# A change to a kernel

A Trainium2 kernel in raw Bass. Each change is traced through the code before it is run; then its result is given, and at the end why.

## The inputs

The reference program's inputs, by name, type and shape:

~~~text
L0_attn_u: float32 [4, 1024, 256]
L0_attn_Wq: float32 [256, 256]
L0_attn_bq: float32 [256]
L0_attn_Wk: float32 [256, 256]
L0_attn_bk: float32 [256]
L0_attn_Wv: float32 [256, 256]
L0_attn_bv: float32 [256]
L0_attn_ssm_k_kernel: float32 [256, 512]
L0_attn_ssm_k_D: float32 [256]
L0_attn_ssm_kernel: float32 [32, 512]
L0_attn_D: float32 [32]
L0_attn_Wo: float32 [256, 256]
L0_attn_bo: float32 [256]
L0_ffn_Wr: float32 [256, 8]
L0_ffn_W1: float32 [8, 256, 1024]
L0_ffn_W2: float32 [8, 1024, 256]
L0_c: float32 [4, 256]
L0_wmod: float32 [256, 1536]
~~~

## The kernel

This version passes the check below. Parts that the changes do not touch are left out, as marked.

~~~python
from contextlib import ExitStack, contextmanager
import numpy as np
import concourse.bass as bass
from concourse import mybir
ALU = mybir.AluOpType
ACT = mybir.ActivationFunctionType
AX = mybir.AxisListType
F32 = mybir.dt.float32
I32 = mybir.dt.int32
U32 = mybir.dt.uint32
F32R = mybir.dt.float32r
P = 128
B, L, D = 4, 1024, 256
TB = L // P
TILES = B * TB
DC = D // P
NJ = 8
HEADS = D // NJ
TAPS = 512
HALF = TAPS
FREQS = 2 * HALF
JT = FREQS // P
JR = JT // 2
JP = JT // 2
CT = HALF // P
BY_PARITY = (*range(0, CT, 2), *range(1, CT, 2))
OFFS = TAPS // P + 1
TOEP = OFFS * P
PAD = P + TAPS + P
E, F, TOPK = 8, 1024, 2
TOKENS = B * L
CAP = -(-TOKENS * TOPK * 5 // (4 * E))
SLOTS = E * CAP
FC = F // P
GROUP = 256
GT = GROUP // P
GROUPS = CAP // GROUP
PAIRS = (E - 2) // 2
FIRST, PAIR, LAST = range(GROUPS), range(GROUPS, 3 * GROUPS), range(GROUPS, 2 * GROUPS)
PIECE = 512
PIECES = 2 * DC * F // PIECE
PASSES = ((0, 0), (0, 1), (1, 0))
ROUNDS = 5
BITS = 30
MODS = 6
SA, CA, GA, SB, CB, GB = range(MODS)
EPS = 1e-5
BANK = 512
ARENA = 27648
SPLIT = 176
def constants():
# ... lines 52 to 59 left out
    return {
# ... lines 61 to 66 left out
        "digit_int": np.tile((4 ** np.arange(BITS // 2 - 1, -1, -1)[:, None] * np.arange(1, 4)).ravel().astype(np.int32), (P, 1)),
        "digit_unit": np.tile((4.0 ** np.arange(BITS // 2 - 1, -1, -1)).astype(np.float32), (P, 1)),
        "expert_id": np.tile(np.arange(E, dtype=np.float32), (P, 1)),
# ... lines 70 to 72 left out
class Chain:
    def __init__(self, eng, sem):
        self.eng, self.sem, self.base, self.n = eng, sem, 0, 0
    def link(self, instruction):
        self.n += 1
        instruction.then_inc(self.sem, 1)
        self.eng.wait_ge(self.sem, self.base + self.n)
    @contextmanager
    def loop(self, times, per):
        start = self.base + self.n
        with self.eng.Fori(0, times) as i:
            self.base, self.n = i * per + start, 0
            yield i
            assert self.n == per, (self.n, per)
        self.base, self.n = start + times * per, 0
def adaln_block(nc, u, w_qkv, b_all, k_taps, kD, ssm, sD, w_out, Wr, W1, W2, cT, wmod, K, out):
    with ExitStack() as ctx:
        def sb(name, shape, dt=F32):
            return ctx.enter_context(nc.sbuf_tensor(name, shape, dt))
        def sem(name):
            return ctx.enter_context(nc.semaphore(name))
        qkv = sb("qkv", [P, TILES, 3 * D])
        arena = sb("arena", [P, ARENA])
        arena_at = nc.sbuf_base - 4 * ARENA
        ps = ctx.enter_context(nc.psum_tensor("ps", [P, 8, BANK], F32))
        def parts(name, start, shape):
            size = int(np.prod(shape[1:]))
            return [nc.alloc_sbuf_tensor_at(f"{name}_{part}", shape, F32R, offset=arena_at + 4 * (start + size * i))
                    for i, part in enumerate(("high", "low"))]
        def region(start, size):
            return arena[:, start:start + size]
        R1, R2, FT, IT, KK0, WO0, WQ0, MA0, BI0, T0 = (
# ... lines 105 to 109 left out
        mod_row = region(MA0 + PAD, 4 * D)
        kD_row = region(MA0 + PAD + 4 * D, D)
        clamp_a = region(T0 + 3072, D)
        clamp_b = region(T0 + 3328, D)
        x_buf = [region(R1 + 2048 * i, 2048).rearrange("p (t d) -> p t d", t=TB) for i in range(2)]
        hT_buf = [region(R2 + 2048 * i, 2048).rearrange("p (c t) -> p c t", c=DC) for i in range(2)]
        wqkvT = region(WQ0, 1536).rearrange("p (c n) -> p c n", c=DC)
        woT = region(WO0, 512).rearrange("p (c n) -> p c n", c=DC)
        bias = region(BI0, 1024)
# ... lines 119 to 128 left out
        toep_raw = [region(WQ0 + TOEP * i, TOEP) for i in range(2)]
# ... lines 130 to 168 left out
        modT = sb("modT", [P, 4, DC, B])
# ... lines 170 to 188 left out
        before = sb("before", [P, 1])
# ... lines 190 to 192 left out
        mod_dram = nc.dram_tensor("mod_scratch", [B, 4 * D], F32)
        ssm_dram = nc.dram_tensor("ssm_scratch", [HEADS, PAD], F32)
        xe_dram = nc.dram_tensor("xe_scratch", [SLOTS + TOKENS, D], F32)
        ye_dram = nc.dram_tensor("ye_scratch", [SLOTS, D], F32)
        stage_done = [sem(f"stage{k}_done") for k in range(8)]
        chain_v, chain_s, chain_g = sem("vector_chain"), sem("scalar_chain"), sem("gpsimd_chain")
        consts_in, c_in, w_qkv_in, kk_in, kD_in, ssm_in, wmod_in, bias_in, dft_in, idft_in = (
            sem(n) for n in ("consts_in", "c_in", "w_qkv_in", "kk_in", "kD_in", "ssm_in", "wmod_in",
                             "bias_in", "dft_in", "idft_in"))
        eps_set, exp_c, siluT_ready, modT_psum, modT_ready, mod_psum, mod_read, mod_ready, mod_out = (
            sem(n) for n in ("eps_set", "exp_c", "siluT_ready", "modT_psum", "modT_ready", "mod_psum", "mod_read",
                             "mod_ready", "mod_out"))
        ident_in = sem("ident_in")
        kkT_ready, kk_spec_psum, ssm_ready, ssm_out = (
            sem(n) for n in ("kkT_ready",
                             "kk_spec_psum", "ssm_ready", "ssm_out"))
        kk_copied, kk_spec_ready = sem("kk_copied"), sem("kk_spec_ready")
        x_in = [sem(f"x_in{i}") for i in range(2)]
        var_ready, std_ready, x_shift_ready, h_ready, hT_psum, hT_ready, qkv_psum, qkv_ready = (
            sem(n) for n in ("var_ready", "std_ready", "x_shift_ready", "h_ready", "hT_psum", "hT_ready", "qkv_psum",
                             "qkv_ready"))
        spec_psum, spec_ready, parity_used, conv_psum, conv_ready, k_turned = (
            sem(n) for n in ("spec_psum", "spec_ready", "parity_used", "conv_psum", "conv_ready", "k_turned"))
        fold_ready = [sem(f"fold_ready{parity}") for parity in range(2)]
        toep_in = [sem(f"toep_in{i}") for i in range(2)]
# ... lines 218 to 242 left out
        def rows_of(b, lo, hi):
            return tile_view[:, :, bass.ds(b, 1), lo:hi].rearrange("p t o n -> p t (o n)")
        def mod_of(table, b, m, shape):
            return table[:, bass.ds(b, 1), m, :].to_broadcast(shape)
        ALL = [P, TB, D]
        HALF_ROW = TB // 2
        u_tiles = u.rearrange("b (t p) d -> b p t d", p=P)
        out_tiles = out.rearrange("b (t p) d -> b p t d", p=P)
        def stage_end(eng, k):
            eng.drain().then_inc(stage_done[k], 1)
            eng.wait_ge(stage_done[k], 5)
        def backwards(v):
            last = v[:, v.shape[1] - 1:v.shape[1]]
            return bass.AP(last.tensor, last.offset, [last.ap[0], [-1, v.shape[1]]])
        kv_flat = [region(R1 + 2048 * i, 2048) for i in range(2)]
        def parity_tiles(v, parity):
            return v.rearrange("p (j o) h e -> p o j h e", o=2)[:, parity]
# ... lines 260 to 262 left out
        def join_parities(engine, dst, src, part, e):
            even, odd = (parity_tiles(src[:, part, :, e], o) for o in range(2))
            mid = part.start + JR // 2
            engine.tensor_tensor(dst[:, part.start:mid, :, e], even, odd, ALU.add)
            return engine.tensor_tensor(dst[:, mid:part.stop, :, e], even, odd, ALU.subtract)
        def spectral_product(eng, engine, link, b, e, width):
# ... lines 269 to 287 left out
            for parity, op in enumerate((ALU.add, ALU.subtract)):
# ... lines 289 to 294 left out
                eng.sem_inc(fold_ready[parity], 1)
        def w_piece(q, part, piece):
            table = (w1_parts if piece < PIECES // 2 else w2_parts)[q][part]
            start = PIECE * (piece % (PIECES // 2))
            return table[:, start:start + PIECE].rearrange("p (s f) -> p s f", f=D)
        def raw_piece(q, piece):
            return w_raw[q][:, 2 * piece:2 * piece + 2]
        block = ctx.enter_context(nc.Block())
        @block.sync
        def _(sp):
            sp.dma_start(c_sb[:], cT.rearrange("(c p) b -> p c b", p=P)).then_inc(c_in, 16)
            for dc in range(DC):
                sp.dma_start(wmod_sb[dc], wmod[dc * P:(dc + 1) * P, :]).then_inc(wmod_in, 16)
            sp.dma_start(x_buf[0], u_tiles[0]).then_inc(x_in[0], 16)
            sp.dma_start(ident[:], K["ident"]).then_inc(ident_in, 16)
            sp.dma_start(kkT.rearrange("p (c o) e -> p c (o e)", o=2),
                         k_taps.rearrange("(c p o) e -> p c (o e)", p=P, o=2)).then_inc(kk_in, 16)
            sp.dma_start(dft, K["dft"].rearrange("(c p) m -> p c m", p=P)).then_inc(dft_in, 16)
            sp.dma_start(x_buf[1], u_tiles[1]).then_inc(x_in[1], 16)
            sp.dma_start(wqkvT, w_qkv.rearrange("(c p) n -> p c n", p=P)).then_inc(w_qkv_in, 16)
            sp.dma_start(bias, b_all.to_broadcast([P, 4 * D])).then_inc(bias_in, 16)
            sp.wait_ge(ssm_ready, 2)
            sp.dma_start(ssm_dram[:, :], ssm_pad[0:HEADS, :]).then_inc(ssm_out, 16)
            sp.dma_start(idft, K["idft"].rearrange("(j p) t -> p j t", p=P)).then_inc(idft_in, 16)
            for dst, name in ((sign, "sign"), (group_ones, "group_ones"),
                              (group_before, "group_before"), (digit_int, "digit_int"),
                              (digit_unit, "digit_unit"), (expert_id, "expert_id"),
                              (slot_base, "slot_base"), (trash_slot, "trash_slot")):
                sp.dma_start(dst[:], K[name]).then_inc(consts_in, 16)
            sp.dma_start(woT, w_out.rearrange("(c p) n -> p c n", p=P)).then_inc(consts_in, 16)
            sp.dma_start(wr_sb[:], Wr.rearrange("(c p) e -> p c e", p=P)).then_inc(consts_in, 16)
            for b in range(2, B):
                sp.wait_ge(hT_psum, 4 * (b - 1))
                sp.dma_start(x_buf[b % 2], u_tiles[b]).then_inc(x_in[b % 2], 16)
            sp.wait_ge(mod_ready, 1)
            sp.dma_start(mod_dram[:, :], mod_row[0:B, :]).then_inc(mod_out, 16)
            sp.wait_ge(ssm_out, 16)
            sp.wait_ge(mod_out, 16)
            sp.wait_ge(consts_in, 160)
            sp.wait_ge(idft_in, 16)
            stage_end(sp, 0)
            with sp.Fori(0, B) as b:
                for parity in range(2):
                    sp.wait_ge(conv_ready, CT * b + CT + (parity + 1) * CT // 2)
                    for half in range(2):
                        dst = tile_view[parity::2, half::2, bass.ds(b, 1), 2 * D:3 * D].rearrange("p t o n -> p t (o n)")
                        sp.dma_start(dst, k_stage[half * P // 2:(half + 1) * P // 2, parity::2]).then_inc(k_turned, 16)
            sp.wait_ge(k_turned, 64 * (B + 1))
            stage_end(sp, 1)
            for h in range(HEADS):
                if h >= 2:
                    sp.wait_ge(toep_low, h - 1)
                shifted = bass.AP(ssm_dram, h * PAD, [[1, P], [1, TOEP]])
                sp.dma_start(toep_raw[h % 2], shifted).then_inc(toep_in[h % 2], 16)
                if h == 1:
                    for b in range(B):
                        sp.dma_start(mod_d[:, b].rearrange("p m d -> p (m d)"),
                                     mod_dram[b:b + 1, :].to_broadcast([P, 4 * D])).then_inc(mod_d_in, 16)
                    sp.wait_ge(zero_set, 1)
# ... lines 354 to 368 left out
            def load_weights(e, q):
                for c in range(DC):
                    sp.dma_start(w_raw[q][:, 4 * c:4 * c + 4],
                                 w1_rows[bass.ds(e, 1), :, c].rearrange("o p s f -> (o p) s f")).then_inc(w_in[q], 16)
                sp.dma_start(w_raw[q][:, 8:16],
                             w2_rows[bass.ds(e, 1)].rearrange("o p c n -> (o p) c n")).then_inc(w_in[q], 16)
            def load_rows(n, s):
                sp.wait_ge(xeT_psum, n + 1)
                sp.dma_start(xe[s], xe_rows[bass.ds(n, 1)].rearrange("o p t d -> (o p) t d")).then_inc(xe_in[s], 16)
            def store_rows(n, s):
                sp.wait_ge(ye_ready, n + 1)
                sp.dma_start(ye_rows[bass.ds(n, 1)].rearrange("o p t d -> (o p) t d"), y_sb[s]).then_inc(ye_out[s], 16)
            def groups(pair, ks):
                for k in ks:
                    e, n = pair * 2 + k // GROUPS, pair * 2 * GROUPS + k
                    if ks is PAIR and k % GROUPS == 0:
                        sp.wait_ge(w_low, PIECES * e)
                        load_weights(e + 1, (k // GROUPS + 1) % 2)
                    if ks is FIRST and k + 2 == GROUPS:
                        sp.wait_ge(rows_out[1], 16 * TILES)
                    if ks is not LAST or k + 2 < 2 * GROUPS:
                        load_rows(n + 2, k % 2)
                    store_rows(n, k % 2)
# ... lines 392 to 401 left out
            for b in range(B):
                for half in range(2):
                    sp.wait_ge(out_ready, 2 * b + half + 1)
                    tiles = slice(half * HALF_ROW, (half + 1) * HALF_ROW)
                    sp.dma_start(out_tiles[b, :, tiles], tile_view[:, tiles, b, 0:D]).then_inc(out_stored, 16)
            sp.wait_ge(out_stored, 16 * 2 * B)
        @block.gpsimd
        def _(pool):
# ... lines 410 to 414 left out
            pool.wait_ge(ssm_in, 32)
            nc.gpsimd.tensor_tensor(ssm_pad[0:HEADS, TOEP - 1:TOEP], ssm_pad[0:HEADS, TOEP - 1:TOEP], sD_sb[:],
                                    ALU.add).then_inc(ssm_ready, 2)
            stage_end(pool, 0)
            pool.wait_ge(kk_spec_ready, 1)
            for b in range(B):
                spectral_product(pool, nc.gpsimd, chain.link, b, slice(SPLIT, D), D - SPLIT)
            stage_end(pool, 1)
            nc.gpsimd.memset(zero, 0.0).then_inc(zero_set, 1)
            with pool.Fori(0, HEADS // 2) as hh:
                for s in range(2):
                    h = hh * 2 + s
                    pool.wait_ge(toep_high, h + 1)
                    nc.gpsimd.tensor_tensor(toep_parts[s][1][:], backwards(toep_raw[s]), toep_parts[s][0][:].bitcast(F32),
                                            ALU.subtract).then_inc(toep_low, 1)
                    for g in range(4):
                        pool.wait_ge(kv_high, 4 * h + g + 1)
                        quarter = slice(512 * g, 512 * g + 512)
                        nc.gpsimd.tensor_tensor(kv_parts[s][1][:, quarter], kv_flat[s][:, quarter],
                                                kv_parts[s][0][:, quarter].bitcast(F32), ALU.subtract).then_inc(kv_low, 1)
            stage_end(pool, 2)
            def prepare_row(b):
                s = b % 2
                if b >= 2:
                    pool.wait_ge(x2_ready, b - 1)
                nc.gpsimd.tensor_tensor(wo_gated[s], woT, mod_d[:, b, 0:1, :].to_broadcast([P, DC, D]), ALU.mult).then_inc(wo_ready, 1)
                nc.gpsimd.tensor_tensor(bo_gated[s], bias[:, 3 * D:4 * D], mod_d[:, b, 0, :], ALU.mult).then_inc(wo_ready, 1)
                pool.wait_ge(wo_ready, 2 * b + 2)
                pool.wait_ge(x_again_in[s], 16 * (b // 2 + 1))
                nc.gpsimd.tensor_tensor(x_again[s], x_again[s], bo_gated[s].unsqueeze(1).to_broadcast(ALL), ALU.add).then_inc(x_ready, 1)
            pool.wait_ge(mod_d_in, 16 * B)
            prepare_row(0)
            prepare_row(1)
            def shift_rows(b):
                pool.wait_ge(scaled2, b + 1)
                h2 = rows_of(b, 2 * D, 3 * D)
                nc.gpsimd.tensor_tensor(h2, h2, mod_d[:, b, 1:2, :].to_broadcast(ALL), ALU.add).then_inc(h2_ready, 1)
            for b in range(B):
                if b + 2 < B:
# ... lines 454 to 458 left out
            def weights_low(e, q, pieces):
                for piece in pieces:
                    pool.wait_ge(w_high, PIECES * e + piece + 1)
                    nc.gpsimd.tensor_tensor(w_piece(q, 1, piece), raw_piece(q, piece), w_piece(q, 0, piece).bitcast(F32),
                                            ALU.subtract).then_inc(w_low, 1)
            for e in range(2):
                weights_low(e, e, range(PIECES))
            pool.wait_ge(xe_zeroed, 160)
            pool.wait_ge(h2_ready, B)
            for r in range(2):
                pool.wait_ge(to_slot_ready, r + 1)
                for tile in range(TILES):
                    nc.gpsimd.indirect_dma_start(
                        xe_dram[:, :], bass.IndirectOffsetOnAxis(ap=to_slot[r][:, tile:tile + 1], axis=0),
                        qkv[:, tile, 2 * D:3 * D], None).then_inc(rows_out[r], 16)
                if r == 0:
                    stage_end(pool, 4)
# ... lines 476 to 478 left out
            def gather(r, tile, source, signal):
                nc.gpsimd.indirect_dma_start(
                    qkv[:, tile, 2 * D * (1 - r):2 * D * (1 - r) + D], None, source,
                    bass.IndirectOffsetOnAxis(ap=from_slot[r][:, tile:tile + 1], axis=0)).then_inc(signal, 16)
# ... lines 483 to 495 left out
            for b in range(B):
                pool.wait_ge(low_rows_in[b], 16 * TB)
                for half in range(2):
                    pool.wait_ge(high_rows_in[b][half], 16 * HALF_ROW)
        @block.scalar
        def _(act):
            def copy(dst, src):
                return nc.scalar.activation(dst, src, ACT.Copy)
            act.wait_ge(c_in, 16)
            nc.scalar.activation(c_exp[:], c_sb[:], ACT.Exp, scale=-1.0).then_inc(exp_c, 1)
            act.wait_ge(eps_set, 1)
            def normalize_x(b):
                x = x_buf[b % 2]
                act.wait_ge(var_ready, b + 1)
                nc.scalar.activation(std[:], mean_var[:, :, 1], ACT.Sqrt, bias=eps[:]).then_inc(std_ready, 1)
                act.wait_ge(x_shift_ready, b + 1)
                for t in range(TB):
                    last = nc.scalar.activation(x[:, t, :], x[:, t, :], ACT.Identity,
                                                scale=std[:, t:t + 1], bias=shift[:, t:t + 1])
                last.then_inc(h_ready, 1)
            def h_turned(b):
                for g in range(4):
                    half, dc = g // 2, g % 2
                    act.wait_ge(hT_psum, 4 * b + g + 1)
                    nc.scalar.activation(hT_buf[b % 2][:, dc, half * BANK:(half + 1) * BANK], ps[:, g], ACT.Identity,
                                         scale=modT[:, 2, dc, b:b + 1], bias=modT[:, 0, dc, b:b + 1]).then_inc(hT_ready, 1)
            normalize_x(0)
            for half in range(2):
                act.wait_ge(kk_spec_psum, half + 1)
                nc.scalar.activation(kk_parity[:, 1024 * half:1024 * half + 1024],
                                     ps[:, 4 + 2 * half:6 + 2 * half].rearrange("p a n -> p (a n)"),
                                     ACT.Copy, scale=1.0 / HALF).then_inc(kk_copied, 1)
            act.wait_ge(modT_ready, 2)
            for b in range(B):
                h_turned(b)
                if b + 1 < B:
                    normalize_x(b + 1)
            stage_end(act, 0)
            def spec_out(b):
                for j in range(JT):
                    act.wait_ge(spec_psum, JT * b + j + 1)
                    if j == 0:
                        act.wait_ge(parity_used, 2 * b + 2)
                    copy(parity_spec[:, j].rearrange("p h e -> p (h e)"), ps[:, j % 4]).then_inc(spec_ready, 1)
            def conv_out(b):
                for i, c in enumerate(BY_PARITY):
                    act.wait_ge(conv_psum, CT * b + i + 1)
                    if i == 0:
                        act.wait_ge(k_turned, 64 * b + 64)
                    copy(k_stage[:, c::CT], ps[:, 4 + c].rearrange("p (h e) -> p h e", h=2)).then_inc(conv_ready, 1)
            spec_out(0)
            spec_out(1)
# ... lines 548 to 553 left out
            with act.Fori(0, HEADS // 2) as hh:
                for s in range(2):
                    h = hh * 2 + s
                    act.wait_ge(toep_in[s], 16 * hh + 16)
                    act.wait_ge(mix_psum, 4 * h + 1)
                    copy(toep_parts[s][0][:], backwards(toep_raw[s])).then_inc(toep_high, 1)
                    for g in range(4):
                        act.wait_ge(kv_ready, 4 * h + g + 1)
# ... lines 562 to 564 left out
            def y_turned(b):
                for g in range(4):
                    act.wait_ge(yT_psum, 4 * b + g + 1)
                    copy(yT[:, g // 2, (g % 2) * BANK:(g % 2 + 1) * BANK], ps[:, 4 + g % 2]).then_inc(yT_ready, 1)
            def normalize(b):
                act.wait_ge(var2_ready, b + 1)
                nc.scalar.activation(std[:], mean_var[:, :, 1], ACT.Sqrt, bias=eps[:]).then_inc(std2_ready, 1)
                act.wait_ge(shift_ready, b + 1)
                for t in range(TB):
                    last = nc.scalar.activation(tile_view[:, t, b, 2 * D:3 * D], tile_view[:, t, b, D:2 * D], ACT.Identity,
                                                scale=std[:, t:t + 1], bias=shift[:, t:t + 1])
                last.then_inc(norm2_ready, 1)
            def h2_turned(b):
                for g in range(4):
                    dc = g // 2
                    act.wait_ge(h2T_psum, 4 * b + g + 1)
                    nc.scalar.activation(h2T[:, dc, (g % 2) * BANK:(g % 2 + 1) * BANK], ps[:, 6 + g % 2], ACT.Identity,
                                         scale=modT[:, 3, dc, b:b + 1], bias=modT[:, 1, dc, b:b + 1]).then_inc(h2T_ready, 1)
# ... lines 583 to 594 left out
            def weights_high(e, q, pieces):
                for piece in pieces:
                    copy(w_piece(q, 0, piece), raw_piece(q, piece)).then_inc(w_high, 1)
# ... lines 598 to 601 left out
            def weight_rows(b):
                act.wait_ge(low_rows_in[b], 16 * TB)
                for t in range(TB):
                    tile = t * B + b
                    row = qkv[:, tile, 2 * D:3 * D]
                    last = nc.scalar.activation(row, row, ACT.Copy, scale=weight[0][:, tile:tile + 1])
                last.then_inc(weighted, 1)
# ... lines 609 to 632 left out
        def _(dve):
            chain = Chain(dve, chain_v)
            link = chain.link
            def tt(o, a, b_, op):
                return nc.vector.tensor_tensor(o, a, b_, op)
            def tile_stats(b, t):
                return nc.vector.bn_stats(stats[:, t, :], x_buf[b % 2][:, t, :])
            def row_stats(b):
                dve.wait_ge(x_in[b % 2], 16 * (b // 2 + 1))
                for t in range(TB):
                    last = tile_stats(b, t)
                link(last)
            def finish_stats(b):
                if b >= 1:
                    dve.wait_ge(h_ready, b)
                for t in range(TB):
                    last = nc.vector.bn_aggr(mean_var[:, t, :], stats[:, t, :])
                last.then_inc(var_ready, 1)
                dve.wait_ge(std_ready, b + 1)
                link(nc.vector.reciprocal(std[:], std[:]))
                dve.wait_ge(var_ready, b + 1)
                nc.vector.scalar_tensor_tensor(shift[:], mean_var[:, :, 0], -1.0, std[:], ALU.mult, ALU.mult).then_inc(x_shift_ready, 1)
                dve.wait_ge(x_shift_ready, b + 1)
            def qkv_out(b):
                for t in range(TB):
                    dve.wait_ge(qkv_psum, TB * b + t + 1)
                    bank = 4 + 2 * (t % 2)
                    tt(qkv[:, t * B + b, :], ps[:, bank:bank + 2].rearrange("p a n -> p (a n)")[:, 0:3 * D], bias[:, 0:3 * D],
                       ALU.add).then_inc(qkv_ready, 1)
                    if b + 2 < B:
                        if t == 0:
                            dve.wait_ge(x_in[b % 2], 16 * (b // 2 + 2))
                        last = tile_stats(b + 2, t)
                if b + 2 < B:
                    link(last)
# ... lines 668 to 680 left out
            link(nc.vector.reciprocal(c_exp[:], c_exp[:]))
            tt(siluT[:], c_sb[:], c_exp[:], ALU.mult).then_inc(siluT_ready, 1)
            dve.wait_ge(modT_psum, 1)
            nc.vector.tensor_copy(modT[:, 0:2], modT_ps[:, 0:2]).then_inc(modT_ready, 1)
            nc.vector.tensor_scalar_add(modT[:, 2:4], modT_ps[:, 2:4], 1.0).then_inc(modT_ready, 1)
            row_stats(0)
            finish_stats(0)
            dve.wait_ge(kk_in, 16)
            dve.wait_ge(kD_in, 16)
            tt(kkT[0:1, 0, :], kkT[0:1, 0, :], kD_row[0:1, :], ALU.add).then_inc(kkT_ready, 1)
            dve.wait_ge(mod_psum, 2)
            nc.vector.tensor_copy(mod_row[0:B, :], ps[0:B, 1:3].rearrange("p a n -> p (a n)")).then_inc(mod_read, 1)
            dve.wait_ge(mod_read, 1)
            row_stats(1)
            finish_stats(1)
            v = mod_row[0:B, 2 * D:3 * D]
            link(nc.vector.tensor_scalar_add(v, v, 1.0))
            for m in (GA - 2, GB - 2):
                v = mod_row[0:B, m * D:(m + 1) * D]
                link(nc.vector.tensor_scalar(clamp_b[0:B, :], v, -1.0, None, ALU.mult))
                nc.vector.tensor_scalar(clamp_a[0:B, :], v, 0.0, 2.0, ALU.is_ge, ALU.mult)
                link(tt(clamp_b[0:B, :], clamp_b[0:B, :], v, ALU.max))
                nc.vector.tensor_scalar_max(clamp_b[0:B, :], clamp_b[0:B, :], 0.25)
                link(nc.vector.tensor_scalar_add(clamp_a[0:B, :], clamp_a[0:B, :], -1.0))
                last = tt(v, clamp_a[0:B, :], clamp_b[0:B, :], ALU.mult)
                if m == GA - 2:
                    link(last)
            last.then_inc(mod_ready, 1)
            dve.wait_ge(bias_in, 16)
            for b in range(B):
                qkv_out(b)
                if b + 2 < B:
                    finish_stats(b + 2)
            stage_end(dve, 0)
            for part in (real, imag):
                last = join_parities(nc.vector, kk_view, kk_parity_view, part, slice(0, D))
            link(last)
# ... lines 718 to 721 left out
            def products(h, s):
                for g in range(4):
                    tiles = slice(8 * g, 8 * g + 8)
                    k_i = qkv[:, tiles, bass.ds(h * NJ + 2 * D, NJ)].unsqueeze(3).to_broadcast([P, 8, NJ, NJ])
                    v_j = qkv[:, tiles, bass.ds(h * NJ + D, NJ)].unsqueeze(2).to_broadcast([P, 8, NJ, NJ])
                    tt(kv_buf[s][:, tiles], k_i, v_j, ALU.mult).then_inc(kv_ready, 1)
            def gate_and_sum(h, s):
                for g in range(4):
                    tiles = slice(8 * g, 8 * g + 8)
                    q_i = qkv[:, tiles, bass.ds(h * NJ, NJ)].unsqueeze(3).to_broadcast([P, 8, NJ, NJ])
                    dve.wait_ge(mix_psum, 4 * h + g + 6)
                    tt(qy[g], ps[:, 4 * s + g].rearrange("p (t i j) -> p t i j", t=8, i=NJ), q_i,
                       ALU.mult).then_inc(mix_read, 1)
                    dve.wait_ge(mix_read, 4 * h + g + 1 + 8)
                    dve.sem_inc(waited, 1)
                    nc.vector.tensor_reduce(qkv[:, tiles, bass.ds(h * NJ, NJ)],
                                            qy[g].rearrange("p t i j -> p t j i"), AX.X, ALU.add)
# ... lines 739 to 766 left out
            def scale_rows(b):
                dve.wait_ge(h2T_psum, 4 * b + 4)
                h2 = rows_of(b, 2 * D, 3 * D)
                tt(h2, h2, mod_d[:, b, 2:3, :].to_broadcast(ALL), ALU.mult).then_inc(scaled2, 1)
            def logits_out(b):
                dve.wait_ge(logit_psum, b + 1)
                dst = logits.rearrange("p (t b) e -> p t b e", b=B)[:, :, b, :]
                nc.vector.tensor_copy(dst, ps[:, 6, 0:TB * E].rearrange("p (t e) -> p t e", t=TB)).then_inc(logit_ready, 1)
# ... lines 775 to 784 left out
            TE = [P, TILES, E]
# ... lines 786 to 810 left out
            def chunked(v, r):
                return v.rearrange("p (q r b) e -> p r q b e", r=2, b=B)[:, r]
# ... lines 813 to 865 left out
            def add_low_rows(b):
                dve.wait_ge(weighted, b + 1)
                rows, x2 = rows_of(b, 2 * D, 3 * D), rows_of(b, D, 2 * D)
                link(tt(rows, rows, mod_of(mod_d, b, 3, ALL), ALU.mult))
                link(tt(x2, x2, rows, ALU.add))
# ... lines 871 to 893 left out
            for b in range(B):
                for half in range(2):
# ... lines 896 to 903 left out
                    rows = tile_view[:, tiles, b, 0:D]
                    tt(rows, rows, tile_view[:, tiles, b, D:2 * D], ALU.add).then_inc(out_ready, 1)
        @block.tensor
        def _(pe):
# ... lines 908 to 921 left out
            def h_transposes(b):
                pe.wait_ge(h_ready, b + 1)
                for g in range(4):
                    half, dc = g // 2, g % 2
                    if b >= 1:
                        pe.wait_ge(hT_ready, 4 * (b - 1) + g + 1)
                    for t in range(4):
                        last = transpose(ps[:, g, t * P:(t + 1) * P],
                                         x_buf[b % 2][:, half * 4 + t, dc * P:(dc + 1) * P], ident[:])
                    last.then_inc(hT_psum, 1)
            def qkv_products(b, half):
                pe.wait_ge(hT_ready, 4 * b + 2 * half + 2)
                for tb in range(half * TB // 2, (half + 1) * TB // 2):
                    bank = 4 + 2 * (tb % 2)
                    if b >= 1 or tb >= 2:
                        pe.wait_ge(qkv_ready, TB * b + tb - 1)
                    elif b == 0:
                        pe.wait_ge(kk_copied, tb + 1)
                    in_order = slice(tb * P, (tb + 1) * P)
                    every_other = slice(tb // 2 * 2 * P + tb % 2, tb // 2 * 2 * P + 2 * P, 2)
                    for lo, hi, times in ((0, 512, in_order), (512, 768, every_other)):
                        for dc in range(DC):
                            last = mm(ps[:, bank + lo // BANK, 0:hi - lo], hT_buf[b % 2][:, dc, times],
                                      wqkvT[:, dc, lo:hi], start=dc == 0, stop=dc == DC - 1)
                    last.then_inc(qkv_psum, 1)
            pe.wait_ge(ident_in, 16)
            pe.wait_ge(modT_ready, 2)
            pe.wait_ge(mod_read, 1)
            pe.wait_ge(dft_in, 16)
# ... lines 951 to 956 left out
                if j % 2:
                    last.then_inc(kk_spec_psum, 1)
            h_transposes(0)
            pe.wait_ge(w_qkv_in, 16)
            for b in range(B):
                qkv_products(b, 0)
                if b + 1 < B:
# ... lines 964 to 967 left out
            def forward(b, groups=range(JT)):
                for n in groups:
                    j, parity = n // 2, n % 2
                    pe.wait_ge(spec_ready, JT * b + n + 1)
                    for c in range(parity, CT, 2):
                        halves = tile_view[:, c::CT, bass.ds(b, 1), 2 * D:3 * D].rearrange("p h o n -> p h (o n)")
                        last = mm(ps[:, n % 4].rearrange("p (h e) -> p h e", h=2), dft[:, c, j * P:(j + 1) * P], halves,
                                  start=c == parity, stop=c == CT - 2 + parity)
                    last.then_inc(spec_psum, 1)
            def inverse(b):
                for i, c in enumerate(BY_PARITY):
                    if i % 2 == 0:
                        pe.wait_ge(fold_ready[i // 2], 2 * b + 2)
                    pe.wait_ge(conv_ready, CT * b + i + 1)
                    for j in range(JP):
                        last = mm(ps[:, 4 + c], idft[:, j, c * P:(c + 1) * P], folded_prod[:, c % 2 * JP + j].rearrange("p h e -> p (h e)"),
                                  start=j == 0, stop=j == JP - 1)
                    last.then_inc(conv_psum, 1)
# ... lines 986 to 1015 left out
            def y_transposes(b):
                for g in range(4):
                    if g >= 2:
                        pe.wait_ge(yT_ready, 4 * b + g - 1)
                    for t in range(4):
                        tb = (g % 2) * 4 + t
                        last = transpose(ps[:, 4 + g % 2, t * P:(t + 1) * P],
                                         tile_view[:, tb, b, (g // 2) * P:(g // 2 + 1) * P], ident[:])
                    last.then_inc(yT_psum, 1)
            def attention_out(b):
                pe.wait_ge(yT_ready, 4 * b + 4)
                pe.wait_ge(wo_ready, 2 * b + 1)
                if b >= 1:
                    pe.wait_ge(x2_ready, b)
                for tb in range(TB):
                    for cc in range(DC):
                        last = mm(ps[:, tb // 2, (tb % 2) * D:(tb % 2 + 1) * D], yT[:, cc, tb * P:(tb + 1) * P],
                                  wo_gated[b % 2][:, cc, :], start=cc == 0, stop=cc == DC - 1)
                last.then_inc(attn_psum, 1)
            def h2_transposes(b):
                pe.wait_ge(norm2_ready, b + 1)
                if b >= 1:
                    pe.wait_ge(logit_ready, b)
                for g in range(4):
                    if g >= 2:
                        pe.wait_ge(h2T_ready, 4 * b + g - 1)
                    for t in range(4):
                        tb = (g % 2) * 4 + t
                        last = transpose(ps[:, 6 + g % 2, t * P:(t + 1) * P],
                                         tile_view[:, tb, b, 2 * D + (g // 2) * P:2 * D + (g // 2 + 1) * P], ident[:])
                    last.then_inc(h2T_psum, 1)
            def router(b):
                pe.wait_ge(h2T_ready, 4 * b + 4)
                for tb in range(TB):
                    for cc in range(DC):
                        last = mm(ps[:, 6, tb * E:(tb + 1) * E], h2T[:, cc, tb * P:(tb + 1) * P], wr_sb[:, cc, :],
                                  start=cc == 0, stop=cc == DC - 1)
                last.then_inc(logit_psum, 1)
# ... lines 1054 to 1082 left out
            def transpose_rows(count, s):
                pe.wait_ge(xe_in[s], 16 * count)
                for dc in range(DC):
                    for t in range(GT):
                        last = transpose(ps[:, 6, dc * GROUP + t * P:dc * GROUP + (t + 1) * P],
                                         xe[s][:, t, dc * P:(dc + 1) * P], ident[:])
                last.then_inc(xeT_psum, 1)
# ... lines 1090 to 1122 left out
def kernel(**inputs):
# ... lines 1124 to 1145 left out
    for name, a in laid_out.items():
        a = np.ascontiguousarray(a)
        arrays[f"in_{name}"] = a
        args.append(nc.dram_tensor(f"in_{name}", a.shape, mybir.dt.from_np(a.dtype), kind="ExternalInput").ap())
    for name, a in constants().items():
        arrays[f"const_{name}"] = a
        tables[name] = nc.dram_tensor(f"const_{name}", a.shape, mybir.dt.from_np(a.dtype), kind="ExternalInput").ap()
    out = nc.dram_tensor("out", [B, L, D], F32, kind="ExternalOutput").ap()
# ... lines 1154 to 1157 left out
~~~

## The check

Each version is built for the chip and then run in the instruction-level simulator with its race detector on. The run must end, and the outputs must be finite and agree with the reference within bounds. A version can fail by a data race, a semaphore race, a deadlock, NaN or inf, wrong values, a read of memory that it has not written, or a refusal by the build. The simulator fills memory that was never written with NaN and refuses most reads of bytes that still belong to an earlier tile.

## Change 1, to the kernel above

~~~diff
--- before.py
+++ after.py
@@ -97,8 +97,10 @@
         ps = ctx.enter_context(nc.psum_tensor("ps", [P, 8, BANK], F32))
         def parts(name, start, shape):
             size = int(np.prod(shape[1:]))
-            return [nc.alloc_sbuf_tensor_at(f"{name}_{part}", shape, F32R, offset=arena_at + 4 * (start + size * i))
-                    for i, part in enumerate(("high", "low"))]
+            return parts_at(name, (start, start + size), shape)
+        def parts_at(name, starts, shape):
+            return [nc.alloc_sbuf_tensor_at(f"{name}_{part}", shape, F32R, offset=arena_at + 4 * start)
+                    for start, part in zip(starts, ("high", "low"))]
         def region(start, size):
             return arena[:, start:start + size]
         R1, R2, FT, IT, KK0, WO0, WQ0, MA0, BI0, T0 = (
@@ -112,7 +114,10 @@
         clamp_a = region(T0 + 3072, D)
         clamp_b = region(T0 + 3328, D)
         x_buf = [region(R1 + 2048 * i, 2048).rearrange("p (t d) -> p t d", t=TB) for i in range(2)]
-        hT_buf = [region(R2 + 2048 * i, 2048).rearrange("p (c t) -> p c t", c=DC) for i in range(2)]
+        h_full = [region(T0 + BANK * i, BANK) for i in range(2)]
+        hT_parts = [parts_at(f"hT{i}", (R2 + 2048 * i, (FT, IT)[i] + 2048), [P, DC, L]) for i in range(2)]
+        wqkv_parts = [parts_at("wqkv0", (KK0, KK0 + 1536), [P, 3 * D]),
+                      parts_at("wqkv1", (KK0 + 768, MA0), [P, 3 * D])]
         wqkvT = region(WQ0, 1536).rearrange("p (c n) -> p c n", c=DC)
         woT = region(WO0, 512).rearrange("p (c n) -> p c n", c=DC)
         bias = region(BI0, 1024)
@@ -202,14 +207,16 @@
         eps_set, exp_c, siluT_ready, modT_psum, modT_ready, mod_psum, mod_read, mod_ready, mod_out = (
             sem(n) for n in ("eps_set", "exp_c", "siluT_ready", "modT_psum", "modT_ready", "mod_psum", "mod_read",
                              "mod_ready", "mod_out"))
-        ident_in = sem("ident_in")
+        ident_in, wo_in = sem("ident_in"), sem("wo_in")
         kkT_ready, kk_spec_psum, ssm_ready, ssm_out = (
             sem(n) for n in ("kkT_ready",
                              "kk_spec_psum", "ssm_ready", "ssm_out"))
         kk_copied, kk_spec_ready = sem("kk_copied"), sem("kk_spec_ready")
         x_in = [sem(f"x_in{i}") for i in range(2)]
-        var_ready, std_ready, x_shift_ready, h_ready, hT_psum, hT_ready, qkv_psum, qkv_ready = (
-            sem(n) for n in ("var_ready", "std_ready", "x_shift_ready", "h_ready", "hT_psum", "hT_ready", "qkv_psum",
+        w_qkv_high, w_qkv_low, h_full_ready, hT_low = (
+            sem(n) for n in ("w_qkv_high", "w_qkv_low", "h_full_ready", "hT_low"))
+        var_ready, std_ready, x_shift_ready, h_ready, hT_psum, hT_high, qkv_psum, qkv_ready = (
+            sem(n) for n in ("var_ready", "std_ready", "x_shift_ready", "h_ready", "hT_psum", "hT_high", "qkv_psum",
                              "qkv_ready"))
         spec_psum, spec_ready, parity_used, conv_psum, conv_ready, k_turned = (
             sem(n) for n in ("spec_psum", "spec_ready", "parity_used", "conv_psum", "conv_ready", "k_turned"))
@@ -321,7 +328,6 @@
                               (digit_unit, "digit_unit"), (expert_id, "expert_id"),
                               (slot_base, "slot_base"), (trash_slot, "trash_slot")):
                 sp.dma_start(dst[:], K[name]).then_inc(consts_in, 16)
-            sp.dma_start(woT, w_out.rearrange("(c p) n -> p c n", p=P)).then_inc(consts_in, 16)
             sp.dma_start(wr_sb[:], Wr.rearrange("(c p) e -> p c e", p=P)).then_inc(consts_in, 16)
             for b in range(2, B):
                 sp.wait_ge(hT_psum, 4 * (b - 1))
@@ -330,23 +336,29 @@
             sp.dma_start(mod_dram[:, :], mod_row[0:B, :]).then_inc(mod_out, 16)
             sp.wait_ge(ssm_out, 16)
             sp.wait_ge(mod_out, 16)
-            sp.wait_ge(consts_in, 160)
+            sp.wait_ge(consts_in, 16 * 9)
             sp.wait_ge(idft_in, 16)
             stage_end(sp, 0)
+            def load_toeplitz(h):
+                shifted = bass.AP(ssm_dram, h * PAD, [[1, P], [1, TOEP]])
+                sp.dma_start(toep_raw[h % 2], shifted).then_inc(toep_in[h % 2], 16)
             with sp.Fori(0, B) as b:
                 for parity in range(2):
                     sp.wait_ge(conv_ready, CT * b + CT + (parity + 1) * CT // 2)
                     for half in range(2):
                         dst = tile_view[parity::2, half::2, bass.ds(b, 1), 2 * D:3 * D].rearrange("p t o n -> p t (o n)")
                         sp.dma_start(dst, k_stage[half * P // 2:(half + 1) * P // 2, parity::2]).then_inc(k_turned, 16)
+            sp.wait_ge(parity_used, 2 * B + 2)
+            load_toeplitz(0)
+            load_toeplitz(1)
             sp.wait_ge(k_turned, 64 * (B + 1))
             stage_end(sp, 1)
             for h in range(HEADS):
                 if h >= 2:
                     sp.wait_ge(toep_low, h - 1)
-                shifted = bass.AP(ssm_dram, h * PAD, [[1, P], [1, TOEP]])
-                sp.dma_start(toep_raw[h % 2], shifted).then_inc(toep_in[h % 2], 16)
+                    load_toeplitz(h)
                 if h == 1:
+                    sp.dma_start(woT, w_out.rearrange("(c p) n -> p c n", p=P)).then_inc(wo_in, 16)
                     for b in range(B):
                         sp.dma_start(mod_d[:, b].rearrange("p m d -> p (m d)"),
                                      mod_dram[b:b + 1, :].to_broadcast([P, 4 * D])).then_inc(mod_d_in, 16)
@@ -415,6 +427,18 @@
             pool.wait_ge(ssm_in, 32)
             nc.gpsimd.tensor_tensor(ssm_pad[0:HEADS, TOEP - 1:TOEP], ssm_pad[0:HEADS, TOEP - 1:TOEP], sD_sb[:],
                                     ALU.add).then_inc(ssm_ready, 2)
+            for dc in range(DC):
+                pool.wait_ge(w_qkv_high, dc + 1)
+                if dc == 1:
+                    pool.wait_ge(ssm_out, 16)
+                nc.gpsimd.tensor_tensor(wqkv_parts[dc][1][:], wqkvT[:, dc], wqkv_parts[dc][0][:].bitcast(F32),
+                                        ALU.subtract).then_inc(w_qkv_low, 1)
+            for b in range(B):
+                for g in range(4):
+                    high, low = (hT_parts[b % 2][a][:, g % 2, g // 2 * BANK:(g // 2 + 1) * BANK] for a in range(2))
+                    pool.wait_ge(hT_high, 4 * b + g + 1)
+                    pool.wait_ge(h_full_ready, 4 * b + g + 1)
+                    nc.gpsimd.tensor_tensor(low, h_full[g % 2], high.bitcast(F32), ALU.subtract).then_inc(hT_low, 1)
             stage_end(pool, 0)
             pool.wait_ge(kk_spec_ready, 1)
             for b in range(B):
@@ -443,6 +467,7 @@
                 pool.wait_ge(x_again_in[s], 16 * (b // 2 + 1))
                 nc.gpsimd.tensor_tensor(x_again[s], x_again[s], bo_gated[s].unsqueeze(1).to_broadcast(ALL), ALU.add).then_inc(x_ready, 1)
             pool.wait_ge(mod_d_in, 16 * B)
+            pool.wait_ge(wo_in, 16)
             prepare_row(0)
             prepare_row(1)
             def shift_rows(b):
@@ -517,9 +542,12 @@
                 for g in range(4):
                     half, dc = g // 2, g % 2
                     act.wait_ge(hT_psum, 4 * b + g + 1)
-                    nc.scalar.activation(hT_buf[b % 2][:, dc, half * BANK:(half + 1) * BANK], ps[:, g], ACT.Identity,
-                                         scale=modT[:, 2, dc, b:b + 1], bias=modT[:, 0, dc, b:b + 1]).then_inc(hT_ready, 1)
+                    nc.scalar.activation(hT_parts[b % 2][0][:, dc, half * BANK:(half + 1) * BANK], ps[:, g], ACT.Identity,
+                                         scale=modT[:, 2, dc, b:b + 1], bias=modT[:, 0, dc, b:b + 1]).then_inc(hT_high, 1)
             normalize_x(0)
+            act.wait_ge(w_qkv_in, 16)
+            for dc in range(DC):
+                copy(wqkv_parts[dc][0][:], wqkvT[:, dc]).then_inc(w_qkv_high, 1)
             for half in range(2):
                 act.wait_ge(kk_spec_psum, half + 1)
                 nc.scalar.activation(kk_parity[:, 1024 * half:1024 * half + 1024],
@@ -653,8 +681,28 @@
                 dve.wait_ge(var_ready, b + 1)
                 nc.vector.scalar_tensor_tensor(shift[:], mean_var[:, :, 0], -1.0, std[:], ALU.mult, ALU.mult).then_inc(x_shift_ready, 1)
                 dve.wait_ge(x_shift_ready, b + 1)
+            def h_rows(b):
+                for g in range(4):
+                    dc = g % 2
+                    dve.wait_ge(hT_psum, 4 * b + g + 1)
+                    if 4 * b + g >= 2:
+                        dve.wait_ge(hT_low, 4 * b + g - 1)
+                    nc.vector.tensor_scalar(h_full[g % 2], ps[:, g], modT[:, 2, dc, b:b + 1], modT[:, 0, dc, b:b + 1],
+                                            ALU.mult, ALU.add).then_inc(h_full_ready, 1)
+            def clamp(m):
+                v = mod_row[0:B, m * D:(m + 1) * D]
+                link(nc.vector.tensor_scalar(clamp_b[0:B, :], v, -1.0, None, ALU.mult))
+                nc.vector.tensor_scalar(clamp_a[0:B, :], v, 0.0, 2.0, ALU.is_ge, ALU.mult)
+                link(tt(clamp_b[0:B, :], clamp_b[0:B, :], v, ALU.max))
+                nc.vector.tensor_scalar_max(clamp_b[0:B, :], clamp_b[0:B, :], 0.25)
+                link(nc.vector.tensor_scalar_add(clamp_a[0:B, :], clamp_a[0:B, :], -1.0))
+                link(tt(v, clamp_a[0:B, :], clamp_b[0:B, :], ALU.mult))
             def qkv_out(b):
                 for t in range(TB):
+                    if t == TB // 4 and b >= 2:
+                        clamp((GA - 2, GB - 2)[b - 2])
+                    if t == TB // 2 and b + 1 < B:
+                        h_rows(b + 1)
                     dve.wait_ge(qkv_psum, TB * b + t + 1)
                     bank = 4 + 2 * (t % 2)
                     tt(qkv[:, t * B + b, :], ps[:, bank:bank + 2].rearrange("p a n -> p (a n)")[:, 0:3 * D], bias[:, 0:3 * D],
@@ -693,24 +741,15 @@
             dve.wait_ge(mod_read, 1)
             row_stats(1)
             finish_stats(1)
+            h_rows(0)
             v = mod_row[0:B, 2 * D:3 * D]
             link(nc.vector.tensor_scalar_add(v, v, 1.0))
-            for m in (GA - 2, GB - 2):
-                v = mod_row[0:B, m * D:(m + 1) * D]
-                link(nc.vector.tensor_scalar(clamp_b[0:B, :], v, -1.0, None, ALU.mult))
-                nc.vector.tensor_scalar(clamp_a[0:B, :], v, 0.0, 2.0, ALU.is_ge, ALU.mult)
-                link(tt(clamp_b[0:B, :], clamp_b[0:B, :], v, ALU.max))
-                nc.vector.tensor_scalar_max(clamp_b[0:B, :], clamp_b[0:B, :], 0.25)
-                link(nc.vector.tensor_scalar_add(clamp_a[0:B, :], clamp_a[0:B, :], -1.0))
-                last = tt(v, clamp_a[0:B, :], clamp_b[0:B, :], ALU.mult)
-                if m == GA - 2:
-                    link(last)
-            last.then_inc(mod_ready, 1)
             dve.wait_ge(bias_in, 16)
             for b in range(B):
                 qkv_out(b)
                 if b + 2 < B:
                     finish_stats(b + 2)
+            dve.sem_inc(mod_ready, 1)
             stage_end(dve, 0)
             for part in (real, imag):
                 last = join_parities(nc.vector, kk_view, kk_parity_view, part, slice(0, D))
@@ -924,13 +963,14 @@
                 for g in range(4):
                     half, dc = g // 2, g % 2
                     if b >= 1:
-                        pe.wait_ge(hT_ready, 4 * (b - 1) + g + 1)
+                        pe.wait_ge(hT_high, 4 * (b - 1) + g + 1)
+                        pe.wait_ge(h_full_ready, 4 * (b - 1) + g + 1)
                     for t in range(4):
                         last = transpose(ps[:, g, t * P:(t + 1) * P],
                                          x_buf[b % 2][:, half * 4 + t, dc * P:(dc + 1) * P], ident[:])
                     last.then_inc(hT_psum, 1)
             def qkv_products(b, half):
-                pe.wait_ge(hT_ready, 4 * b + 2 * half + 2)
+                pe.wait_ge(hT_low, 4 * b + 2 * half + 2)
                 for tb in range(half * TB // 2, (half + 1) * TB // 2):
                     bank = 4 + 2 * (tb % 2)
                     if b >= 1 or tb >= 2:
@@ -941,8 +981,9 @@
                     every_other = slice(tb // 2 * 2 * P + tb % 2, tb // 2 * 2 * P + 2 * P, 2)
                     for lo, hi, times in ((0, 512, in_order), (512, 768, every_other)):
                         for dc in range(DC):
-                            last = mm(ps[:, bank + lo // BANK, 0:hi - lo], hT_buf[b % 2][:, dc, times],
-                                      wqkvT[:, dc, lo:hi], start=dc == 0, stop=dc == DC - 1)
+                            for i, (a, x) in enumerate(PASSES):
+                                last = mm(ps[:, bank + lo // BANK, 0:hi - lo], hT_parts[b % 2][a][:, dc, times],
+                                          wqkv_parts[dc][x][:, lo:hi], start=dc == 0 and i == 0, stop=dc == DC - 1 and i == 2)
                     last.then_inc(qkv_psum, 1)
             pe.wait_ge(ident_in, 16)
             pe.wait_ge(modT_ready, 2)
@@ -957,7 +998,7 @@
                 if j % 2:
                     last.then_inc(kk_spec_psum, 1)
             h_transposes(0)
-            pe.wait_ge(w_qkv_in, 16)
+            pe.wait_ge(w_qkv_low, 2)
             for b in range(B):
                 qkv_products(b, 0)
                 if b + 1 < B:
~~~

### Trace

1. The diff, hunk by hunk.
- `parts_at` takes two explicit starts; `parts` forwards to it with `(start, start + size)`.
- `hT_buf` becomes `hT_parts`: highs at R2 and R2+2048, lows at FT+2048 and IT+2048. `wqkv_parts` uses KK0, KK0+1536, KK0+768 and MA0, each 768 words. `h_full` is two 512-word buffers at T0.
- New semaphores: `wo_in`, `w_qkv_high`, `w_qkv_low`, `h_full_ready`, `hT_low`. `hT_ready` becomes `hT_high`.
- SP: `woT` moves to stage 2. `consts_in` is waited at 144. Toeplitz loads 0 and 1 move to the end of stage 1.
- Pool: makes the low parts in stage 0 and waits `wo_in` before `prepare_row`.
- ACT: writes the high parts of h and w_qkv.
- DVE: adds `h_rows`, moves the clamps inside `qkv_out`, and signals `mod_ready` with `sem_inc`.
- PE: makes three passes per product, with waits on the new semaphores.

2. Addresses. The line that assigns R1 to T0 is left out, as are the views between `bias` and `toep_raw`. `dft` is used as c in 0..3 with 512 columns, so 2048 words. `idft` is likewise 4 by 512 = 2048. The lows at FT+2048 and IT+2048 start just past both. `wqkv0` high is KK0..KK0+768, `wqkv1` high KK0+768..KK0+1536, and `wqkv0` low KK0+1536..KK0+2304. `wqkv1` low is MA0..MA0+768. PAD = 128+512+128 = 768 and `mod_row` starts at MA0+PAD, so the low ends where `mod_row` begins. These four are disjoint. Where `kkT`, `kk_parity` and `wmod_sb` lie is not printed and is not guessed.

3. Does `wqkv1` low overwrite `ssm_pad` before it is stored? That placement would fit MA0. Pool waits `ssm_out` 16 when dc == 1, and the store's full 16 means that its data has landed. Before it, SP waits `ssm_ready` 2, which Pool raises before the new loop, so no cycle forms. Closed.

4. The w_qkv split. SP's DMA raises `w_qkv_in` to 16. ACT waits for 16 and makes two copies, so `w_qkv_high` becomes 1, then 2. Pool waits dc+1 and subtracts into the low, so `w_qkv_low` becomes 2. PE waits 2 before any product. Pool's inputs and output are all in SBUF, and the bitcast to F32 matches the Toeplitz subtract. Closed.

5. `h_full` slots. For index n = 4b+g, DVE waits `hT_low` n-1 when n >= 2. The previous user of slot g%2 is n-2, whose subtract brings `hT_low` to n-1. At n=2 the wait is 1, at n=9 it is 8, at n=15 it is 14. Pool waits `h_full_ready` n+1 and `hT_high` n+1. The write-after-read and read-after-write orders both hold.

6. Reuse of `hT_parts[b % 2]`. Batch 2's high follows `hT_psum` 9, raised by `h_transposes(2)`, which PE issues after both halves of batch 0's products. The Trainium skill's TensorE page says that matmuls start and complete in program order, so batch 0's reads are over. Pool's low follows `hT_high`. Products wait `hT_low` 4b+2half+2: batch 0 waits 2 and 4, batch 3 waits 14 and 16. Groups 0,1 cover the first 512 times for both dc, groups 2,3 the rest. Closed.

7. PSUM banks 0..3. `h_transposes(b)` waits both `hT_high` and `h_full_ready` at 4(b-1)+g+1, so PE overwrites a bank only after both readers have finished.

8. Can ACT and DVE read one bank together? For batch 0, DVE reaches `h_rows(0)` after `finish_stats(1)`, which needs `std_ready` 2. ACT issues that after `h_turned(0)`, so the reads are ordered. For batch 1, both engines wait `hT_psum` 5 and read `ps[:, 0]`. No line orders them. The Trainium skill's PSUM page says that two engines' reads of one bank and quadrant raise `PSUM_COLLISION` on the chip. The two reads conflict on no value, however. Whether the simulator's detector counts read against read as a bank conflict is not shown. This stays open as the main risk.

9. Deadlock in stage 0. DVE in `qkv_out(0)` at t=4 waits `hT_psum` 5..8. PE has finished `qkv_products(0, 0)`, whose last needed `qkv_ready` is 2 (tb=3), already given by t=0,1. `h_transposes(1)` needs `h_ready` 2, which follows `x_shift_ready` 2 from before the loop. It also needs `hT_high` and `h_full_ready` 1..4, given by batch 0. For b=2, `h_rows(3)` needs `h_ready` 4, whose shift comes from `finish_stats(3)` after `qkv_out(1)`. At b=3 there is no `h_rows`. ACT's weight copies wait only a DMA. `h_rows(0)` needs `hT_low` 1 and 2; Pool gets there after `ssm_out` and the weight subtracts. No cycle.

10. DVE operands. `tensor_scalar` takes one PSUM input, two [P,1] fp32 pointer scalars from `modT`, and writes fp32 SBUF. `modT` was written by DVE, and linked completions of later DVE instructions are waited before `h_rows`. Closed.

11. Clamps. `clamp(0)` runs at b=2, t=2 and `clamp(2)` at b=3, t=2, `GA - 2` and `GB - 2` being 0 and 2. All end in `link`, which waits completion, so the sequencer's `sem_inc(mod_ready, 1)` afterwards cannot run ahead of `mod_row`. The +1 on m=2 is linked before, so its order with that clamp is kept. `mod_out` is waited before stage 0 ends.

12. Constants. Eight tables plus `wr_sb` give 9·16 = 144. The removed `woT` load now raises `wo_in`, and Pool, its only printed reader, waits for it. WO0 held `woT` throughout stages 1 and 2 before, so no printed user is displaced.

13. Early Toeplitz loads write WQ0..WQ0+1280 in stage 1. Does `spectral_product`, partly left out, still use WQ0? SP has waited `conv_ready` CT·3+CT+CT = 20 for the last batch. That follows the last inverse, which waits `fold_ready` 2b+2, hence both engines' products. `parity_used` 2B+2 = 10 matches ACT's pattern of 2 initial plus 2 per batch. Source `ssm_dram` landed in stage 0. Load h=2 waits `toep_low` 1; each h is loaded once, and `toep_in` reaches 16 per slot as ACT expects. Closed.

14. PE flags. `start` holds only at dc=0, i=0 and `stop` at dc=1, i=2; `PASSES` has three entries, so six matmuls form each group. The two column ranges lie in separate banks. Pairs are high·high, high·low and low·high, with high+low restoring both operands. DVE's multiply-add may round differently from ACT's by an ulp, and the low carries the difference. Values hold.

15. Weighing. No printed line gives a certain fault. The riskiest new access is DVE's read of `ps[:, g]` beside ACT's. PE's double wait closes it against overwriting, but nothing orders the two reads. Unprinted placements of `kkT` or `wmod_sb` under KK0 are a lesser doubt. The forecast is a pass, with a race or bank conflict as the alternative.

Verdict before the run: it passes the check (chance of passing: 66 in 100).

### Result

The version failed with a data race.

~~~text
PsumBankConflict: PSUM bank conflict (core 0): DVE READ(ps) and the earlier Activation READ(ps) both use PSUM bank 0, partitions 0-31, and nothing orders them: the earlier instruction is Activation instruction #28 and engine DVE is only synchronized with Activation instructions through #27.
Prior Instruction I-1330 : ACT Activation wait:S[hT_psum]>=5 out=[dt.float32r@hT1_high_51_set:[[2048, 128], [1, 512]]] in=[dt.float32@ps_set:[[4096, 128], [1, 512]], dt.float32@modT_set+1:[[32, 128], [1, 1]], dt.float32@modT_set+17:[[32, 128], [1, 1]], 0] func=ActivationFunctionType.Identity  update:S[hT_high]++1
Current Instruction I-2176 : DVE TensorScalarPtr wait:S[hT_low]>=3 out=[dt.float32@arena_set+23552:[[27648, 128], [1, 512]]] in=[dt.float32@ps_set:[[4096, 128], [1, 512]], dt.float32@modT_set+17:[[32, 128], [1, 1]], dt.float32@modT_set+1:[[32, 128], [1, 1]]] op0=AluOpType.mult reverse0=False op1=AluOpType.add reverse1=False apply_transpose=False is_tensor_scalar_addr=False is_scalar_tensor_tensor=False is_tensor_tensor_scan=False negate_second_output=False  update:S[h_full_ready]++1
~~~

## Trying a fix

Step 8 found it. Activation waits `hT_psum` 5 and reads `ps` bank 0 into `hT1_high`; the DVE instruction is `h_rows(1)` at g = 0, its `hT_low` 3 being 4 + 0 - 1. Neither awaits the other. A repair must put DVE's read behind Activation's `hT_high` increment.

~~~diff
--- before.py
+++ after.py
@@ -686,4 +686,5 @@
                     dc = g % 2
                     dve.wait_ge(hT_psum, 4 * b + g + 1)
+                    dve.wait_ge(hT_high, 4 * b + g + 1)
                     if 4 * b + g >= 2:
                         dve.wait_ge(hT_low, 4 * b + g - 1)
~~~

With n = 4b+g, DVE reads bank g only after `hT_high` reaches n+1, so Activation's read is over, and PE's double wait still guards the refill. `h_turned(b)` itself waits only `hT_psum`; the statistics that `normalize_x(b)` needs are finished before `h_rows(b)`, so no cycle forms. The risk is a fault hidden behind this one, above all in unprinted arena views or the early Toeplitz loads. A pass is likelier. Chance of passing: 82 in 100.

The patched version passed the check.

The run confirms that DVE's wait for `hT_high` 4b+g+1 orders the two reads, and that no later fault shows in the check; the patched version was not run on a chip. The patch cures the fault and gives up the overlap of both engines on one bank. The cause's "A repair must put DVE's read behind" is false: for b >= 1, ACT could instead wait for `h_full_ready` before its read.

## Why change 1 failed

The rule is from the Trainium skill's PSUM page: ScalarE and VectorE may not use one PSUM bank and quadrant at once, two reads included. A chip would be harmed whenever the reads overlap: that page measures the collision error and mostly wrong read data for this pairing. Before the change only ACT read banks 0 to 3 for h, so its wait on PE was enough.

The trace in hindsight. Step 8 found the exact pair and even cited `PSUM_COLLISION`. It kept this as the main risk but discounted it with "The two reads conflict on no value, however", leaving open whether the simulator's detector counts two reads. The check's list does not name a PSUM bank conflict, but the PSUM page counts reads against reads. That page, with the two wait lines of `h_turned` and `h_rows`, made the version wrong for the chip and a failure the better forecast before the run.

Step 15's "No printed line gives a certain fault" is therefore false. Its phrase that PE's double wait "closes it against overwriting" is true but answers a different hazard. Step 8 was right that batch 0 is ordered through `std_ready` 2.

Step 11 has a wrong number: `GB` is 5, so `GB - 2` is 3 and the second call is `clamp(3)`, not `clamp(2)`. The +1 is on block 2 of `mod_row`, which neither clamp touches, so the slip has no part in the failure.

To carry over. When a change gives a second engine an access to a PSUM bank and quadrant that another engine already uses, look for a wait, or a chain of waits, that puts one engine's access after the other's has completed. A shared wait on the TensorE producer orders neither reader against the other, and two unordered reads of one bank and quadrant by different engines are a conflict too.
